# Pipelined layer: convolution-GRU mixer, masked cross-attention, routed experts

A Trainium2 kernel in raw Bass, and a series of changes to it. Each change is traced through the code, then its result is given.

The kernel takes 16 groups of four sequences through three stages, and `pipeline` runs stage a for one group, b (cross-attention) for the group before it and c (experts) for the one before that. Each engine has its own instruction stream, and counting semaphores order the streams: `upto` and `whole` turn a group index and a place in the group into a threshold through `PER_GROUP`. In stage b TensorE projects keys, values and queries into PSUM banks, ScalarE copies out the even projections and VectorE the odd ones. For each of eight score steps ScalarE copies `maskb` into both `score_banks` (`sE` and `sO`), TensorE adds the scores with `start=False`, VectorE takes the row maximum, and ScalarE takes the exponential. `sE` and `sO` also serve as projection banks, and `sE` as a bank of the feed-forward product.

## The inputs

The reference program's inputs, by name, type and shape:

~~~text
x: float32 [64, 128, 128]
ctx_1024: float32 [64, 120, 128]
L0_attn_conv_dw_w: float32 [128, 1, 3]
L0_attn_conv_dw_b: float32 [128]
L0_attn_conv_pw_w: float32 [128, 128]
L0_attn_conv_pw_b: float32 [128]
L0_attn_conv_norm_g: float32 [128]
L0_attn_gru_norm_g: float32 [128]
L0_attn_gru_w: float32 [256, 128]
L0_attn_ff_norm_g: float32 [128]
L0_attn_ff_w1: float32 [512, 128]
L0_attn_ff_b1: float32 [512]
L0_attn_ff_w2: float32 [128, 512]
L0_attn_ff_b2: float32 [128]
L0_xattn_Wq: float32 [128, 1024]
L0_xattn_bq: float32 [1024]
L0_xattn_Wk: float32 [128, 1024]
L0_xattn_bk: float32 [1024]
L0_xattn_Wv: float32 [128, 1024]
L0_xattn_bv: float32 [1024]
L0_xattn_Wo: float32 [1024, 128]
L0_xattn_bo: float32 [128]
L0_ffn_gate_w: float32 [128, 16]
L0_ffn_gate_b: float32 [16]
L0_ffn_shared_wg: float32 [128, 64]
L0_ffn_shared_wu: float32 [128, 64]
L0_ffn_shared_wd: float32 [64, 128]
L0_ffn_experts_wg: float32 [16, 128, 64]
L0_ffn_experts_wu: float32 [16, 128, 64]
L0_ffn_experts_wd: float32 [16, 64, 128]
~~~

## The kernel

This version passes the check below. Parts that the changes do not touch are left out, as marked.

~~~python
from contextlib import ExitStack
import concourse.bass as bass
from concourse import mybir
ALU = mybir.AluOpType
ACT = mybir.ActivationFunctionType
F32 = mybir.dt.float32
BF16 = mybir.dt.bfloat16
U32 = mybir.dt.uint32
F32R = mybir.dt.float32r
AX_X = mybir.AxisListType.X
P = 128
T = 128
NSEQ = 64
SEQ = 4
G = NSEQ // SEQ
S = 120
H = 16
DK = 64
NCH = H * DK // P
E = 16
I = 64
F = 512
FCH = F // P
W = SEQ * T
SW = SEQ * S
PAIRS = 2 * SEQ
LAG = 2
RING = LAG + 1
RS = E + 2 * I
COLS = ["dw0", "dw1", "dw2", "dwb", "g_conv", "g_gru", "g_ff"] + [f"b1_{c}" for c in range(FCH)] + \
    [f"bq{j}" for j in range(NCH)] + [f"bk{j}" for j in range(NCH)] + [f"bv{j}" for j in range(NCH)]
ROWS = 3 * P + E
PER_GROUP = {
    "x_loaded": 16, "ctx_loaded": 16, "out0_stored": 16, "out1_stored": 16, "out2_stored": 16, "out3_stored": 16,
    "sums": 3, "floored": 3, "rms": 3, "normed": 3, "x_bpw": 1, "x_bff": 1, "x_all": 1,
    "a_bank": 14, "normT": 3, "normT_lo": 2, "conv2": 1, "conv1": 1, "conv0": 1, "mixed": 1,
    "gate_tanh": 1, "hid_tanh": 1, "keep": 1, "keep0": 1, "inp": 1, "sig": 1, "cand": 1, "drive": 1, "scan": 1,
    "gru_sum": 1, "gelu": 4, "mixer": 2,
    "ln1_stats": 4, "ln1_mv": 4, "ln1_eps": 1, "ln1_rstd": 1, "ln1_out": 4, "x1T_hi": 1, "x1T": 1, "x1_bo": 1,
    "ctx_hi": 1, "ctx_split": 1, "proj": 24, "proj_act": 12, "proj_dve": 12, "masked": 16, "scores": 16, "negmax": 16, "probs": 16,
    "probsT": 16, "probsT_sb": 16, "rinv": 16, "normal": 16, "pv": 8, "headsT_sb": 8,
    "wo": 4, "attn_sum": 4, "ln2_stats": 4, "ln2_mv": 4, "ln2_eps": 4, "ln2_rstd": 4, "ln2_out": 4,
    "x2T": 1, "x2T_hi": 1, "x2T_sb": 1, "rs": 2, "logits": 2, "route_tanh": 1, "route_sig": 1, "top": 4, "top_at": 4,
    "top_f": 1, "top_sum": 1, "top_rec": 1, "top_w": 1, "one0": 1, "one1": 1, "w0": 1, "w1": 1, "gates": 1,
    "sh_tanh": 2, "sh_gate": 2, "sh_act": 2, "shT": 1, "shT_sb": 1,
    "eg": 8, "eu": 8, "e_tanh": 8, "e_gate": 8, "e_act": 8, "e_weighted": 8, "eT": 8, "eT_sb": 8,
    "down": 4, "moe_sum": 4, "ln3_stats": 4, "ln3_mv": 4, "ln3_eps": 4, "ln3_rstd": 4, "ln3_out": 4,
}
SPLIT = ["gru", "ff1", "wk", "wv", "wq", "wrs", "wg", "wu"]
LATE_LOADS = ["wk", "wv", "wq", "ff2", "wo", "wrs", "wg", "wu", "wd", "wsd"]
ONCE = ["waits_held", "mixer_weights", *[f"{n}_in" for n in LATE_LOADS], "w_hi", "w_lo", "ident", "identb", "mask0", "mask", "iota", "iotaf", "ones", "gammas", "bq8", "powers", "pads"]
A_USE = {n: k for k, n in enumerate(
    ["T0", "pw", "T1", "gate", "hid", "Th", "T2"] + [f"up{k}" for k in range(FCH)] + ["ff2_0", "ff2_1", "Tx1"])}
def layer_kernel(nc, x, ctxT, w_pw, w_gru, w_ff1, w_ff2, cols, rows, w_q, w_k, w_v, w_o, w_g, w_u, w_rs, w_d, w_sd, out):
    with ExitStack() as ctx:
        def sb(name, shape, dt=F32):
            return ctx.enter_context(nc.sbuf_tensor(name, shape, dt))
        sem = {n: ctx.enter_context(nc.semaphore(n)) for n in [*PER_GROUP, *ONCE]}
        def later(g):
            return not (isinstance(g, int) and g == 0)
        def upto(name, g, k=0):
            return g * PER_GROUP[name] + (k + 1) * (16 if name.endswith(("loaded", "stored")) else 1)
        def whole(name, g):
            return g * PER_GROUP[name] + PER_GROUP[name]
        def settle(eng):
            eng.sem_inc(sem["waits_held"], 1)
        def pair(name, shape):
            return sb(f"{name}_hi", shape, F32R), sb(f"{name}_lo", shape, F32R)
# ... lines 69 to 111 left out
        def bank(name):
            return ctx.enter_context(nc.psum_tensor(name, [P, 512], F32))
# ... lines 114 to 120 left out
        ff2_banks = [sE, ma]
        score_banks = [sE, sO]
        def seqs(ap, n=SEQ):
            return ap.rearrange("p (b n) -> p b n", b=n)
        def c_(name, n=1):
            k = COLS.index(name)
            return col[:, k:k + n]
        brow = {"pw": row[:, 0:P], "ff2": row[:, P:2 * P], "bo": row[:, 2 * P:3 * P], "gate": row[:, 3 * P:3 * P + E]}
        def over_seqs(ap):
            return ap.unsqueeze(1).to_broadcast([P, SEQ, ap.shape[1]])
        def staged(name, src):
            return raw[name], src
        mixer_loads = [(col[:], cols), (row[:], rows.to_broadcast([P, ROWS])), (pw[:], w_pw),
                       staged("gru", w_gru), staged("ff1", w_ff1)]
        MIXER_WEIGHTS = 16 * len(mixer_loads)
        late_loads = {"wk": staged("wk", w_k), "wv": staged("wv", w_v), "wq": staged("wq", w_q),
                      "ff2": (ff2[:], w_ff2), "wo": (wo[:], w_o),
                      "wrs": staged("wrs", w_rs), "wg": staged("wg", w_g), "wu": staged("wu", w_u), "wd": (wd[:], w_d), "wsd": (wsd[:], w_sd)}
        block = ctx.enter_context(nc.Block())
        def pipeline(eng, body):
            body(0, None, None)
            body(1, 0, None)
            body(2, 1, 0)
            with eng.Fori(2, G - 1) as i:
                body(i + 1, i, i - 1)
            body(None, G - 1, G - 2)
            body(None, None, G - 1)
        @block.sync
        def _(sp):
            for dst, src in mixer_loads:
                sp.dma_start(dst, src).then_inc(sem["mixer_weights"], 16)
            def body(a, b, c):
                if a is not None:
                    for n in ("sums", "normed", "x_bpw", "x_bff"):
                        if later(a):
                            sp.wait_ge(sem[n], upto(n, a - 1, 0))
                        settle(sp)
                    sp.dma_start(xt[:], x[bass.ds(a * SEQ, SEQ)].rearrange("b t d -> t b d")).then_inc(sem["x_loaded"], 16)
                    if later(a):
                        sp.wait_ge(sem["ctx_split"], whole("ctx_split", a - 1))
                    settle(sp)
                    sp.dma_start(cT[:], ctxT[bass.ds(a, 1)].rearrange("o d s -> d (o s)")).then_inc(sem["ctx_loaded"], 16)
                    if not later(a):
                        for n in LATE_LOADS:
                            dst, src = late_loads[n]
                            sp.dma_start(dst, src).then_inc(sem[f"{n}_in"], 16)
                if c is not None:
                    for q in range(SEQ):
                        sp.wait_ge(sem["ln3_out"], upto("ln3_out", c, q))
                        settle(sp)
                        sp.dma_start(out[bass.ds(c * SEQ + q, 1)].rearrange("b t d -> (b t) d"),
                                     y[:, q, :]).then_inc(sem[f"out{q}_stored"], 16)
            pipeline(sp, body)
            for q in range(SEQ):
                sp.wait_ge(sem[f"out{q}_stored"], whole(f"out{q}_stored", G - 1))
        @block.tensor
        def _(pe):
            mm = nc.tensor.matmul
            pe.wait_ge(sem["mixer_weights"], MIXER_WEIGHTS)
            pe.wait_ge(sem["ident"], 1)
            def turn(dst, src):
                return nc.tensor.transpose(dst, src, ident[0:src.shape[0], 0:src.shape[0]])
            def product(dst, lhsT, rhs):
                mm(dst, lhsT[0], rhs[0], start=True, stop=False)
                mm(dst, lhsT[0], rhs[1], start=False, stop=False)
                return mm(dst, lhsT[1], rhs[0], start=False, stop=True)
            def cols_of(operand, lo, hi):
                return [part[:, lo:hi] for part in operand]
            def a_norm_T(a, n):
                pe.wait_ge(sem["normed"], upto("normed", a, n))
                if n == 0:
                    if later(a):
                        pe.wait_ge(sem["x1T"], whole("x1T", a - 1))
                elif n == 1:
                    pe.wait_ge(sem["mixed"], upto("mixed", a))
                else:
                    pe.wait_ge(sem["gru_sum"], upto("gru_sum", a))
                for q in range(SEQ):
                    ins = turn(ma[:, q * P:(q + 1) * P], xn[:, q, :])
                ins.then_inc(sem["a_bank"], 1)
            def a_pw(a):
                pe.wait_ge(sem["conv0"], upto("conv0", a))
                pe.wait_ge(sem["normT"], upto("normT", a, 0))
                for q in range(SEQ):
                    ins = mm(ma[:, q * P:(q + 1) * P], cv[:, q, :], pw[:], start=True, stop=True)
                ins.then_inc(sem["a_bank"], 1)
            def a_gate(a):
                if not later(a):
                    pe.wait_ge(sem["w_lo"], SPLIT.index("gru") + 1)
                pe.wait_ge(sem["normT_lo"], upto("normT_lo", a, 0))
                product(ma[:], cols_of(split["gru"], P, 2 * P), cols_of(nT, 0, W)).then_inc(sem["a_bank"], 1)
            def a_hid(a):
                pe.wait_ge(sem["gate_tanh"], upto("gate_tanh", a))
                product(ma[:], cols_of(split["gru"], 0, P), cols_of(nT, 0, W)).then_inc(sem["a_bank"], 1)
# ... lines 215 to 220 left out
            def a_ff1(a, f, c=None):
# ... lines 222 to 225 left out
                elif f == 1:
                    pe.wait_ge(sem["proj_act"], upto("proj_act", a, 1))
                elif f == 2:
                    pe.wait_ge(sem["proj_dve"], upto("proj_dve", a, 1))
                elif c is not None:
                    pe.wait_ge(sem["eT_sb"], upto("eT_sb", c, 6))
# ... lines 232 to 242 left out
            def a_x1_T(a):
                for q in range(SEQ):
                    pe.wait_ge(sem["ln1_out"], upto("ln1_out", a, q))
                    ins = turn(ma[:, q * P:(q + 1) * P], x1[:, q, :])
                ins.then_inc(sem["a_bank"], 1)
            def proj_free(b, n):
# ... lines 249 to 256 left out
                elif n < 2:
                    if later(b):
                        pe.wait_ge(sem["probs"], upto("probs", b - 1, 14 + n))
                elif n < 6:
                    if later(b):
                        pe.wait_ge(sem["probsT_sb"], upto("probsT_sb", b - 1, 14 + n - 4))
                else:
                    if later(b):
                        pe.wait_ge(sem["attn_sum"], whole("attn_sum", b - 1))
            def b_project(b, lo, hi):
                for n in range(lo, hi):
                    proj_free(b, n)
                    dst = proj_banks[n]
                    kind, j = projections[n]
                    if n == 0:
                        pe.wait_ge(sem["ctx_split"], whole("ctx_split", b))
                    if j == 0 and not later(b):
                        pe.wait_ge(sem["w_lo"], SPLIT.index(f"w{kind}") + 1)
                    if kind == "v":
                        q, half = j // 2, (j % 2) * 512
                        ins = product(dst[0:S, :], cols_of(cS, q * S, (q + 1) * S), cols_of(split["wv"], half, half + 512))
                    elif kind == "k":
                        ins = product(dst[:, 0:SW], cols_of(split["wk"], j * P, (j + 1) * P), cols_of(cS, 0, SW))
                    else:
                        if j == 0:
                            pe.wait_ge(sem["x1T"], whole("x1T", b))
                        ins = product(dst[:], cols_of(split["wq"], j * P, (j + 1) * P), cols_of(x1T, 0, W))
                    ins.then_inc(sem["proj"], 1)
            def b_scores(b, p):
                q, half = p // 2, p % 2
                if p == 0:
                    pe.wait_ge(sem["proj_act"], upto("proj_act", b, 14 // 2))
                    pe.wait_ge(sem["proj_dve"], upto("proj_dve", b, 15 // 2))
                elif p == 1:
                    pe.wait_ge(sem["proj_act"], upto("proj_act", b, 18 // 2))
                    pe.wait_ge(sem["proj_dve"], upto("proj_dve", b, 19 // 2))
                pe.wait_ge(sem["masked"], upto("masked", b, 2 * p + 1))
                for i in range(4):
                    j = 4 * half + i
                    for r in range(2):
                        ins = mm(score_banks[r][:, i * S:(i + 1) * S], qT[r * DK:(r + 1) * DK, j, q * T:(q + 1) * T],
                                 kT[r * DK:(r + 1) * DK, j, q * S:(q + 1) * S], start=False, stop=True,
                                 skip_group_check=True)
                        if i == 3:
                            ins.then_inc(sem["scores"], 1)
            def b_probs_T(b, p):
                for r in range(2):
                    if p:
                        pe.wait_ge(sem["probsT_sb"], upto("probsT_sb", b, 2 * p - 2 + r))
                    elif r == 0:
                        pe.wait_ge(sem["proj_dve"], upto("proj_dve", b, 23 // 2))
                    else:
                        pe.wait_ge(sem["proj_dve"], upto("proj_dve", b, 21 // 2))
                    pe.wait_ge(sem["normal"], upto("normal", b, 2 * p + r))
                    for i in range(4):
                        ins = turn((t0, t1)[r][0:S, i * T:(i + 1) * T], pr[:, p % RING, r, i, :])
                    ins.then_inc(sem["probsT"], 1)
            def b_pv(b, p):
# ... lines 315 to 320 left out
                else:
                    pe.wait_ge(sem["proj_act"], whole("proj_act", b))
                    pe.wait_ge(sem["proj_dve"], whole("proj_dve", b))
                for k in range(8):
                    h, r = 8 * half + k, k % 2
# ... lines 326 to 381 left out
            def c_down(c, q):
# ... lines 383 to 386 left out
                for j in range(E // 2):
                    mm(m1[:, 0:P], eT[:, j, :], wd[:, j, :], start=(j == 0), stop=False)
                mm(m1[:, 0:P], sT[:, q * T:(q + 1) * T], wsd[:], start=False, stop=True).then_inc(sem["down"], 1)
            def body(a, b, c):
                A, B, C = a is not None, b is not None, c is not None
# ... lines 392 to 410 left out
                for s in range(PAIRS + LAG):
# ... lines 412 to 432 left out
                    if A and s == 8:
                        a_norm_T(a, 2)
                    if C and s < PAIRS:
                        c_up(c, s)
                    if A:
                        if s == 1:
                            a_pw(a)
                        elif s == 3:
                            a_norm_T(a, 1)
                        elif s == 4:
                            a_gate(a)
                        elif s == 6:
                            a_scan_T(a)
                        elif s == 8:
                            b_project(a, 2, 4)
                        elif s == 9:
                            a_ff1(a, 3, c)
                    if B and s > LAG and odd:
                        b_wo(b, (s - LAG) // 2)
            pipeline(pe, body)
        @block.scalar
        def _(act):
            f = nc.scalar.activation
            act.wait_ge(sem["gammas"], 1)
            act.wait_ge(sem["bq8"], 1)
            act.wait_ge(sem["mask"], 1)
            def w_high(names):
                for n in names:
                    if n in LATE_LOADS:
                        act.wait_ge(sem[f"{n}_in"], 16)
                    f(split[n][0][:], raw[n], ACT.Copy).then_inc(sem["w_hi"], 1)
            act.wait_ge(sem["mixer_weights"], MIXER_WEIGHTS)
            w_high(SPLIT[0:2])
            def a_sums(a, n):
                src = (xt, xm, xg)[n]
                if n == 0:
                    act.wait_ge(sem["x_loaded"], whole("x_loaded", a))
                    if later(a):
                        act.wait_ge(sem["floored"], whole("floored", a - 1))
                else:
                    act.wait_ge(sem[("mixed", "gru_sum")[n - 1]], upto(("mixed", "gru_sum")[n - 1], a))
                    act.wait_ge(sem["floored"], upto("floored", a, n - 1))
                if n:
                    act.wait_ge(sem["a_bank"], upto("a_bank", a, A_USE[f'T{n - 1}']))
# ... lines 477 to 481 left out
            def a_norm(a, n):
                act.wait_ge(sem["a_bank"], upto("a_bank", a, A_USE[f'T{n}']))
                gamma = c_(("g_conv", "g_gru", "g_ff")[n])
                if n == 0:
                    if later(a):
                        act.wait_ge(sem["conv0"], upto("conv0", a - 1))
                    dst = xc[:, :, 2:T + 2]
                else:
                    if n == 1:
                        if later(a):
                            act.wait_ge(sem["a_bank"], upto("a_bank", a - 1, A_USE['up3']))
                    else:
                        act.wait_ge(sem["a_bank"], upto("a_bank", a, A_USE['hid']))
                    dst = seqs(nT[0][:])
                f(dst, seqs(ma[:]), ACT.Identity, scale=gamma).then_inc(sem["normT"], 1)
            def a_conv(a):
                act.wait_ge(sem["normT"], upto("normT", a, 0))
                if later(a):
                    act.wait_ge(sem["a_bank"], upto("a_bank", a - 1, A_USE['pw']))
                f(cv[:], xc[:, :, 2:T + 2], ACT.Identity, scale=c_("dw2"), bias=c_("dwb")).then_inc(sem["conv2"], 1)
            def a_gate(a):
                act.wait_ge(sem["a_bank"], upto("a_bank", a, A_USE['gate']))
                if later(a):
                    act.wait_ge(sem["scan"], upto("scan", a - 1))
                f(gin[:], ma[:], ACT.Tanh, scale=0.5).then_inc(sem["gate_tanh"], 1)
            def a_hid(a):
                act.wait_ge(sem["a_bank"], upto("a_bank", a, A_USE['hid']))
                if later(a):
                    act.wait_ge(sem["drive"], upto("drive", a - 1))
                f(hin[:], ma[:], ACT.Tanh, scale=0.5).then_inc(sem["hid_tanh"], 1)
# ... lines 512 to 517 left out
            def a_x1T(a):
                act.wait_ge(sem["a_bank"], upto("a_bank", a, A_USE['Tx1']))
                if later(a):
                    act.wait_ge(sem["proj"], whole("proj", a - 1))
                f(x1T[0][:], ma[:], ACT.Copy).then_inc(sem["x1T_hi"], 1)
            def b_project(b, lo, hi):
                for n in range(lo, hi):
                    if n % 2:
                        continue
                    act.wait_ge(sem["proj"], upto("proj", b, n))
                    src = proj_banks[n]
                    kind, j = projections[n]
                    if n == 12 and not later(b):
                        act.wait_ge(sem["w_lo"], len(SPLIT))
                    if n == 0:
                        if later(b):
                            act.wait_ge(sem["scores"], whole("scores", b - 1))
                    if n == 8:
                        if later(b):
                            act.wait_ge(sem["pv"], whole("pv", b - 1))
                    if kind == "v":
                        ins = f(vv[:, j // 2, (j % 2) * 512:(j % 2) * 512 + 512], src[0:S, :], ACT.Copy)
                    elif kind == "k":
                        ins = f(kT[:, j, :], src[:, 0:SW], ACT.Identity, bias=c_(f"bk{j}"))
                    else:
                        ins = f(qT[:, j, :], src[:], ACT.Identity, bias=c_(f"bq{j}"), scale=DK ** -0.5)
                    ins.then_inc(sem["proj_act"], 1)
            def b_mask(b, p, r):
                if p:
                    act.wait_ge(sem["probs"], upto("probs", b, 2 * (p - 1) + r))
                elif r:
                    act.wait_ge(sem["proj_dve"], upto("proj_dve", b, 13 // 2))
                else:
                    act.wait_ge(sem["proj_act"], upto("proj_act", b, 12 // 2))
                f(seqs(score_banks[r][:, 0:4 * S]), maskb[:].unsqueeze(1).to_broadcast([P, 4, S]),
                  ACT.Copy).then_inc(sem["masked"], 1)
            def b_probs(b, p, r):
                if p >= RING:
                    act.wait_ge(sem["probsT"], upto("probsT", b, 2 * (p - RING) + 1))
                else:
                    if later(b):
                        former = max(m for m in range(PAIRS) if m % RING == p)
                        act.wait_ge(sem["probsT"], upto("probsT", b - 1, 2 * former + 1))
                act.wait_ge(sem["negmax"], upto("negmax", b, 2 * p + r))
                for i in range(4):
                    ins = f(pr[:, p % RING, r, i, :], score_banks[r][:, i * S:(i + 1) * S], ACT.Exp,
                            bias=nm[:, p % 2, r, i:i + 1], accum_out=rsum[:, p % 2, r, i, :])
                ins.then_inc(sem["probs"], 1)
            def c_x2T(c):
                act.wait_ge(sem["x2T"], upto("x2T", c))
                if later(c):
                    act.wait_ge(sem["eu"], whole("eu", c - 1))
                f(x2T[0][:], m0[:], ACT.Copy).then_inc(sem["x2T_hi"], 1)
            def c_router(c):
                act.wait_ge(sem["logits"], upto("logits", c, 1))
                f(rt[:], lg[:], ACT.Tanh, scale=0.5).then_inc(sem["route_tanh"], 1)
            def c_shared(c):
                for k, src in enumerate((m1, m0)):
                    act.wait_ge(sem["rs"], upto("rs", c, k))
                    if k == 0:
                        if later(c):
                            act.wait_ge(sem["shT"], whole("shT", c - 1))
                    v = seqs(src[:, 0:2 * RS], 2)[:, :, E:E + I]
                    f(ash[:, 2 * k:2 * k + 2, :], v, ACT.Tanh, scale=0.5).then_inc(sem["sh_tanh"], 1)
            def c_sharedT(c):
                act.wait_ge(sem["shT"], upto("shT", c))
                if later(c):
                    act.wait_ge(sem["down"], whole("down", c - 1))
                f(sT[:], m1[0:I, :], ACT.Copy).then_inc(sem["shT_sb"], 1)
            def c_tanh(c, n):
                act.wait_ge(sem["eg"], upto("eg", c, n))
                if n:
                    act.wait_ge(sem["e_act"], upto("e_act", c, n - 1))
                elif later(c):
                    act.wait_ge(sem["e_act"], whole("e_act", c - 1))
                f(et[:], m0[:], ACT.Tanh, scale=0.5).then_inc(sem["e_tanh"], 1)
            def c_actT(c, q):
                if q:
                    act.wait_ge(sem["down"], upto("down", c, q - 1))
                for k, src in enumerate((m0, m1)):
                    act.wait_ge(sem["eT"], upto("eT", c, 2 * q + k))
                    f(eT[:, 4 * k:4 * k + 4, :], seqs(src[:]), ACT.Copy).then_inc(sem["eT_sb"], 1)
            def body(a, b, c):
                A, B, C = a is not None, b is not None, c is not None
                if B:
                    b_project(b, 4, 6)
                if C:
                    c_x2T(c)
                if A:
                    a_sums(a, 0)
                if B:
                    b_project(b, 6, 8)
                if B:
                    b_project(b, 8, 9)
                    a_x1T(b)
                if C:
                    c_shared(c)
                if B:
                    b_project(b, 9, 13)
                if C:
                    c_router(c)
                if B:
                    b_project(b, 13, 15)
                    b_mask(b, 0, 0)
                    b_mask(b, 0, 1)
                    b_project(b, 15, 18)
                    b_probs(b, 0, 0)
                    b_project(b, 18, 20)
                if C:
                    c_sharedT(c)
                if B:
                    b_probs(b, 0, 1)
                    b_mask(b, 1, 0)
                    b_mask(b, 1, 1)
                if A:
                    a_norm(a, 0)
                for s in range(PAIRS + LAG):
                    even = s > 1 and s % 2 == 0
                    if C and even:
                        c_actT(c, s // 2 - 1)
                    if B and 0 < s < PAIRS:
                        b_probs(b, s, 0)
                    if C and s < PAIRS and s % 2:
                        c_tanh(c, s)
                    if B and s == 1:
                        b_project(b, 22, 23)
                    if B and 0 < s < PAIRS:
                        b_probs(b, s, 1)
                        if s < PAIRS - 1:
                            b_mask(b, s + 1, 0)
                            b_mask(b, s + 1, 1)
                    if B and s == 0:
                        b_project(b, 20, 21)
                    if C and s < PAIRS and s % 2 == 0:
                        c_tanh(c, s)
                    if A:
                        if s == 0:
                            a_conv(a)
                        elif s == 2:
                            a_sums(a, 1)
                            if not later(a):
                                w_high(SPLIT[2:5])
                        elif s == 3:
                            a_norm(a, 1)
                        elif s == 4:
                            a_gate(a)
                        elif s == 5:
                            a_hid(a)
                        elif s == 7:
# ... lines 667 to 669 left out
                        elif s == 8:
                            b_project(a, 0, 2)
                            a_norm(a, 2)
                            b_project(a, 2, 4)
                        elif s == 9:
                            for k in range(FCH):
# ... lines 676 to 678 left out
        def _(dve):
            V = nc.vector
# ... lines 681 to 708 left out
            def a_x1_low(a):
                dve.wait_ge(sem["x1T_hi"], upto("x1T_hi", a))
                if later(a):
                    dve.wait_ge(sem["proj"], whole("proj", a - 1))
                V.tensor_tensor(x1T[1][:], ma[:], x1T[0][:].bitcast(F32), ALU.subtract).then_inc(sem["x1T"], 1)
            def a_conv(a):
                dve.wait_ge(sem["conv2"], upto("conv2", a))
                V.scalar_tensor_tensor(cv[:], xc[:, :, 1:T + 1], c_("dw1"), cv[:], ALU.mult, ALU.add).then_inc(sem["conv1"], 1)
                dve.wait_ge(sem["conv1"], upto("conv1", a))
                V.scalar_tensor_tensor(cv[:], xc[:, :, 0:T], c_("dw0"), cv[:], ALU.mult, ALU.add).then_inc(sem["conv0"], 1)
            def a_mixed(a):
                dve.wait_ge(sem["a_bank"], upto("a_bank", a, A_USE['pw']))
                dve.wait_ge(sem["x_bpw"], upto("x_bpw", a))
                V.tensor_tensor(xm[:], seqs(ma[:]), xm[:], ALU.add).then_inc(sem["mixed"], 1)
            def a_gru_keep(a):
                dve.wait_ge(sem["gate_tanh"], upto("gate_tanh", a))
                V.tensor_scalar(keep[:], seqs(gin[:]), -0.5, 0.5, ALU.mult, ALU.add).then_inc(sem["keep"], 1)
                dve.wait_ge(sem["keep"], upto("keep", a))
                V.tensor_scalar(gin[:], gin[:], 0.5, 0.5, ALU.mult, ALU.add).then_inc(sem["inp"], 1)
                V.memset(keep[:, :, 0:1], 0.0).then_inc(sem["keep0"], 1)
# ... lines 729 to 743 left out
            def a_gru_sum(a):
                dve.wait_ge(sem["a_bank"], upto("a_bank", a, A_USE['Th']))
                if later(a):
                    dve.wait_ge(sem["x_all"], upto("x_all", a - 1))
                V.tensor_tensor(xg[:], seqs(ma[:]), xm[:], ALU.add).then_inc(sem["gru_sum"], 1)
            def a_mixer(a):
                dve.wait_ge(sem["x_all"], upto("x_all", a))
                for k in range(2):
                    two = slice(2 * k, 2 * k + 2)
                    dve.wait_ge(sem["a_bank"], upto("a_bank", a, A_USE[f'ff2_{k}']))
                    V.tensor_tensor(xz[:, two, :], seqs(ff2_banks[k][:])[:, two, :], xz[:, two, :], ALU.add).then_inc(sem["mixer"], 1)
                    dve.wait_ge(sem["mixer"], upto("mixer", a, k))
                    for q in (2 * k, 2 * k + 1):
# ... lines 757 to 761 left out
            def a_ln1(a):
# ... lines 763 to 767 left out
                for q in range(SEQ):
                    V.tensor_scalar(x1[:, q, :], xz[:, q, :], mv1[:, q, 0:1], rs1[:, q:q + 1],
                                    ALU.subtract, ALU.mult).then_inc(sem["ln1_out"], 1)
            def b_project(b, lo, hi):
                for n in range(lo, hi):
                    if n % 2 == 0:
                        continue
                    dve.wait_ge(sem["proj"], upto("proj", b, n))
                    src = proj_banks[n]
                    kind, j = projections[n]
                    if n == 13 and not later(b):
                        dve.wait_ge(sem["w_lo"], len(SPLIT))
                    if n == 1:
                        if later(b):
                            dve.wait_ge(sem["scores"], whole("scores", b - 1))
                    if n == 9:
                        if later(b):
                            dve.wait_ge(sem["pv"], whole("pv", b - 1))
                    if kind == "v":
                        ins = V.tensor_copy(vv[:, j // 2, (j % 2) * 512:(j % 2) * 512 + 512], src[0:S, :])
                    elif kind == "k":
                        ins = V.tensor_scalar(kT[:, j, :], src[:, 0:SW], c_(f"bk{j}"), None, ALU.add)
                    else:
                        ins = V.tensor_scalar(qT[:, j, :], src[:], DK ** -0.5, c_(f"bq{j}"), ALU.mult, ALU.add)
                    ins.then_inc(sem["proj_dve"], 1)
            def b_max(b, p):
                for r in range(2):
                    dve.wait_ge(sem["scores"], upto("scores", b, 2 * p + r))
                    V.tensor_reduce(nm[:, p % 2, r, :], seqs(score_banks[r][:, 0:4 * S]), AX_X, ALU.max,
                                    negate=True).then_inc(sem["negmax"], 1)
            def b_probs_T(b, p):
                if p:
# ... lines 800 to 803 left out
                for k in range(2):
                    dve.wait_ge(sem["probsT"], upto("probsT", b, 2 * p + k))
                    V.tensor_copy(pT[:, 4 * k:4 * k + 4, :], seqs((t0, t1)[k][0:S, :])).then_inc(sem["probsT_sb"], 1)
            def b_recips(b, p, r):
                dve.wait_ge(sem["probs"], upto("probs", b, 2 * p + r))
                V.reciprocal(ri[:, p % 2, r, :, :], rsum[:, p % 2, r, :, :]).then_inc(sem["rinv"], 1)
            def b_heads_T(b, p):
# ... lines 811 to 828 left out
            def b_ln2(b, q):
                dve.wait_ge(sem["ln2_rstd"], upto("ln2_rstd", b, q))
                if later(b):
                    dve.wait_ge(sem["x2T"], whole("x2T", b - 1))
                V.tensor_scalar(x2[:, q, :], xa[:], mv2[:, 0:1], rs2[:], ALU.subtract, ALU.mult).then_inc(sem["ln2_out"], 1)
            def c_x2_low(c):
                dve.wait_ge(sem["x2T_hi"], upto("x2T_hi", c))
                if later(c):
                    dve.wait_ge(sem["eu"], whole("eu", c - 1))
                V.tensor_tensor(x2T[1][:], m0[:], x2T[0][:].bitcast(F32), ALU.subtract).then_inc(sem["x2T_sb"], 1)
            def c_logits(c):
                for k, src in enumerate((m1, m0)):
                    dve.wait_ge(sem["sh_tanh"], upto("sh_tanh", c, k))
                    V.tensor_tensor(lg[:, 2 * k:2 * k + 2, :], seqs(src[:, 0:2 * RS], 2)[:, :, 0:E],
                                    brow["gate"].unsqueeze(1).to_broadcast([P, 2, E]), ALU.add).then_inc(sem["logits"], 1)
            def c_shared(c):
                for k, src in enumerate((m1, m0)):
                    dve.wait_ge(sem["sh_tanh"], upto("sh_tanh", c, k))
                    v = seqs(src[:, 0:2 * RS], 2)
                    sl = slice(2 * k, 2 * k + 2)
                    V.scalar_tensor_tensor(ash[:, sl, :], ash[:, sl, :], 1.0, v[:, :, E:E + I], ALU.add, ALU.mult).then_inc(sem["sh_gate"], 1)
                    dve.wait_ge(sem["sh_gate"], upto("sh_gate", c, k))
                    V.scalar_tensor_tensor(ash[:, sl, :], ash[:, sl, :], 0.5, v[:, :, E + I:RS],
                                           ALU.mult, ALU.mult).then_inc(sem["sh_act"], 1)
# ... lines 853 to 863 left out
            def c_gates(c):
# ... lines 865 to 878 left out
                for o, w, k in ((o0, q0, 0), (o1, q1, 1)):
                    dve.wait_ge(sem[f"one{k}"], upto(f"one{k}", c))
                    V.tensor_tensor(w[:], o[:], tw[:, :, k:k + 1].to_broadcast([P, SEQ, E]), ALU.mult).then_inc(sem[f"w{k}"], 1)
                dve.wait_ge(sem["w0"], upto("w0", c))
                dve.wait_ge(sem["w1"], upto("w1", c))
# ... lines 884 to 907 left out
            def c_ln3(c, q):
                dve.wait_ge(sem["ln3_rstd"], upto("ln3_rstd", c, q))
                if later(c):
                    dve.wait_ge(sem[f"out{q}_stored"], upto(f"out{q}_stored", c - 1))
                V.tensor_scalar(y[:, q, :], ys[:], mv3[:, 0:1], rs3[:], ALU.subtract, ALU.mult).then_inc(sem["ln3_out"], 1)
            def body(a, b, c):
                A, B, C = a is not None, b is not None, c is not None
# ... lines 915 to 994 left out
        def _(pool):
            GP = nc.gpsimd
            GP.memset(ident[:], 0.0).then_inc(sem["ones"], 1)
            GP.memset(maskb[:], 0.0).then_inc(sem["mask0"], 1)
            pool.wait_ge(sem["ones"], 1)
            GP.affine_select(out=ident[:], in_=ident[:], pattern=[[-1, P]], compare_op=ALU.not_equal, fill=1.0,
                             base=0, channel_multiplier=1).then_inc(sem["ident"], 1)
            pool.wait_ge(sem["ident"], 1)
            GP.tensor_copy(identb[:], ident[:]).then_inc(sem["identb"], 1)
            pool.wait_ge(sem["mask0"], 1)
            GP.affine_select(out=maskb[:], in_=maskb[:], pattern=[[-1, S]], compare_op=ALU.is_ge, fill=-1e10,
                             base=0, channel_multiplier=1).then_inc(sem["mask"], 1)
            GP.iota(iota_i[:], pattern=[[1, E]], base=0, channel_multiplier=0).then_inc(sem["iota"], 1)
            pool.wait_ge(sem["powers"], 2)
            pool.wait_ge(sem["mixer_weights"], MIXER_WEIGHTS)
            def w_low(names):
                for n in names:
                    pool.wait_ge(sem["w_hi"], SPLIT.index(n) + 1)
                    GP.tensor_tensor(split[n][1][:], raw[n], split[n][0][:].bitcast(F32), ALU.subtract).then_inc(sem["w_lo"], 1)
            w_low(SPLIT[0:2])
            def b_context(b):
                pool.wait_ge(sem["ctx_loaded"], whole("ctx_loaded", b))
                if later(b):
                    pool.wait_ge(sem["proj"], whole("proj", b - 1))
                settle(pool)
                GP.tensor_copy(cS[0][:], cT[:]).then_inc(sem["ctx_hi"], 1)
                pool.wait_ge(sem["ctx_hi"], upto("ctx_hi", b))
                GP.tensor_tensor(cS[1][:], cT[:], cS[0][:].bitcast(F32), ALU.subtract).then_inc(sem["ctx_split"], 1)
            def a_normed(a, n):
                src = (xt, xm, xg)[n]
# ... lines 1025 to 1029 left out
                else:
                    if later(a):
                        pool.wait_ge(sem["a_bank"], upto("a_bank", a - 1, A_USE['T2']))
                GP.tensor_tensor(xn[:], src[:], rr[:].unsqueeze(2).to_broadcast([P, SEQ, P]), ALU.mult).then_inc(sem["normed"], 1)
            def a_residuals(a):
                if later(a):
# ... lines 1036 to 1040 left out
            def a_all(a):
                pool.wait_ge(sem["gru_sum"], upto("gru_sum", a))
                pool.wait_ge(sem["x_bff"], upto("x_bff", a))
                GP.tensor_tensor(xz[:], xz[:], xg[:], ALU.add).then_inc(sem["x_all"], 1)
            def a_ln1(a):
                pool.wait_ge(sem["ln1_mv"], whole("ln1_mv", a))
                GP.tensor_tensor(ve1[:], mv1[:, :, 1], eps[:], ALU.add).then_inc(sem["ln1_eps"], 1)
                pool.wait_ge(sem["ln1_eps"], upto("ln1_eps", a))
                GP.tensor_tensor(rs1[:], ve1[:], power[:], ALU.pow).then_inc(sem["ln1_rstd"], 1)
            def a_x1_bo(a):
                pool.wait_ge(sem["ln1_out"], whole("ln1_out", a))
                if later(a):
                    pool.wait_ge(sem["attn_sum"], whole("attn_sum", a - 1))
                GP.tensor_tensor(x1b[:], x1[:], over_seqs(brow["bo"]), ALU.add).then_inc(sem["x1_bo"], 1)
            def b_normal(b, p, r):
                pool.wait_ge(sem["rinv"], upto("rinv", b, 2 * p + r))
                GP.tensor_tensor(pr[:, p % RING, r, :, :], pr[:, p % RING, r, :, :],
                                 ri[:, p % 2, r, :, :].to_broadcast([P, 4, S]), ALU.mult).then_inc(sem["normal"], 1)
            def ln(g, q, n, mv, ve, rs):
                pool.wait_ge(sem[f"ln{n}_mv"], upto(f"ln{n}_mv", g, q))
                GP.tensor_tensor(ve[:], mv[:, 1:2], eps[:, 0:1], ALU.add).then_inc(sem[f"ln{n}_eps"], 1)
                pool.wait_ge(sem[f"ln{n}_eps"], upto(f"ln{n}_eps", g, q))
                GP.tensor_tensor(rs[:], ve[:], power[:, 0:1], ALU.pow).then_inc(sem[f"ln{n}_rstd"], 1)
# ... lines 1064 to 1075 left out
            def body(a, b, c):
                A, B, C = a is not None, b is not None, c is not None
                if B:
                    a_ln1(b)
                if A:
                    a_normed(a, 0)
                if B:
                    a_x1_bo(b)
                if A:
                    a_residuals(a)
                for s in range(PAIRS + LAG):
                    odd = s % 2
                    if B and s < PAIRS:
                        b_normal(b, s, 0)
                    if C and odd and s < PAIRS:
                        c_weight(c, s)
                    if B and s < PAIRS:
                        b_normal(b, s, 1)
                    if C and s > 1 and not odd:
                        ln(c, s // 2 - 1, 3, mv3, ve3, rs3)
                    if C and not odd and s < PAIRS:
                        c_weight(c, s)
                    if B and s > LAG and odd:
                        ln(b, (s - LAG) // 2, 2, mv2, ve2, rs2)
                    if A:
                        if s == 2:
                            a_normed(a, 1)
                            if not later(a):
                                w_low(SPLIT[2:5])
                        elif s == 4:
                            b_context(a)
                        elif s == 7:
                            a_normed(a, 2)
                            a_all(a)
                            if not later(a):
                                w_low(SPLIT[5:])
            pipeline(pool, body)
def kernel(**inputs):
# ... lines 1114 to 1117 left out
    L, X, M = "L0_attn_", "L0_xattn_", "L0_ffn_"
    def chunks(v):
        return v.reshape(-1, P, *v.shape[1:]).swapaxes(0, 1)
# ... lines 1121 to 1140 left out
    for name, v in laid.items():
        arrays[f"in_{name}"] = np.ascontiguousarray(v)
        aps[name] = nc.dram_tensor(f"in_{name}", v.shape, F32, kind="ExternalInput").ap()
    aps["out"] = nc.dram_tensor("out_y", [NSEQ, T, P], F32, kind="ExternalOutput").ap()
# ... lines 1145 to 1148 left out
~~~

## The check

Each version is built for the chip and then run in the instruction-level simulator with its race detector on. The run must end, and the outputs must be finite and agree with the reference within bounds. A version can fail by a data race (a PSUM bank conflict among them), a semaphore race, a deadlock, NaN or inf, wrong values, a read of memory that it has not written, or a refusal by the build. The simulator fills memory that was never written with NaN and refuses most reads of bytes that still belong to an earlier tile.

## Change 1, to the kernel above

~~~diff
--- before.py
+++ after.py
@@ -37,7 +37,7 @@
     "gate_tanh": 1, "hid_tanh": 1, "keep": 1, "keep0": 1, "inp": 1, "sig": 1, "cand": 1, "drive": 1, "scan": 1,
     "gru_sum": 1, "gelu": 4, "mixer": 2,
     "ln1_stats": 4, "ln1_mv": 4, "ln1_eps": 1, "ln1_rstd": 1, "ln1_out": 4, "x1T_hi": 1, "x1T": 1, "x1_bo": 1,
-    "ctx_hi": 1, "ctx_split": 1, "proj": 24, "proj_act": 12, "proj_dve": 12, "masked": 16, "scores": 16, "negmax": 16, "probs": 16,
+    "ctx_hi": 1, "ctx_split": 1, "proj": 24, "proj_act": 12, "proj_dve": 12, "scores": 16, "negmax": 16, "probs": 16,
     "probsT": 16, "probsT_sb": 16, "rinv": 16, "normal": 16, "pv": 8, "headsT_sb": 8,
     "wo": 4, "attn_sum": 4, "ln2_stats": 4, "ln2_mv": 4, "ln2_eps": 4, "ln2_rstd": 4, "ln2_out": 4,
     "x2T": 1, "x2T_hi": 1, "x2T_sb": 1, "rs": 2, "logits": 2, "route_tanh": 1, "route_sig": 1, "top": 4, "top_at": 4,
@@ -141,7 +141,7 @@
             body(0, None, None)
             body(1, 0, None)
             body(2, 1, 0)
-            with eng.Fori(2, G - 1) as i:
+            for i in range(2, G - 1):
                 body(i + 1, i, i - 1)
             body(None, G - 1, G - 2)
             body(None, None, G - 1)
@@ -178,6 +178,8 @@
             mm = nc.tensor.matmul
             pe.wait_ge(sem["mixer_weights"], MIXER_WEIGHTS)
             pe.wait_ge(sem["ident"], 1)
+            pe.wait_ge(sem["identb"], 1)
+            pe.wait_ge(sem["mask"], 1)
             def turn(dst, src):
                 return nc.tensor.transpose(dst, src, ident[0:src.shape[0], 0:src.shape[0]])
             def product(dst, lhsT, rhs):
@@ -290,7 +292,11 @@
                 elif p == 1:
                     pe.wait_ge(sem["proj_act"], upto("proj_act", b, 18 // 2))
                     pe.wait_ge(sem["proj_dve"], upto("proj_dve", b, 19 // 2))
-                pe.wait_ge(sem["masked"], upto("masked", b, 2 * p + 1))
+                if p:
+                    pe.wait_ge(sem["probs"], upto("probs", b, 2 * p - 1))
+                for r in range(2):
+                    mm(score_banks[r][:, 0:4 * S], identb[:], maskb[:].unsqueeze(1).to_broadcast([P, 4, S]),
+                       start=True, stop=False, skip_group_check=True)
                 for i in range(4):
                     j = 4 * half + i
                     for r in range(2):
@@ -455,7 +461,6 @@
             f = nc.scalar.activation
             act.wait_ge(sem["gammas"], 1)
             act.wait_ge(sem["bq8"], 1)
-            act.wait_ge(sem["mask"], 1)
             def w_high(names):
                 for n in names:
                     if n in LATE_LOADS:
@@ -617,18 +622,13 @@
                 if C:
                     c_router(c)
                 if B:
-                    b_project(b, 13, 15)
-                    b_mask(b, 0, 0)
-                    b_mask(b, 0, 1)
-                    b_project(b, 15, 18)
+                    b_project(b, 13, 18)
                     b_probs(b, 0, 0)
                     b_project(b, 18, 20)
                 if C:
                     c_sharedT(c)
                 if B:
                     b_probs(b, 0, 1)
-                    b_mask(b, 1, 0)
-                    b_mask(b, 1, 1)
                 if A:
                     a_norm(a, 0)
                 for s in range(PAIRS + LAG):
@@ -643,9 +643,6 @@
                         b_project(b, 22, 23)
                     if B and 0 < s < PAIRS:
                         b_probs(b, s, 1)
-                        if s < PAIRS - 1:
-                            b_mask(b, s + 1, 0)
-                            b_mask(b, s + 1, 1)
                     if B and s == 0:
                         b_project(b, 20, 21)
                     if C and s < PAIRS and s % 2 == 0:
~~~

The change replaces ScalarE's `b_mask` copies and the `masked` semaphore with TensorE matmuls of `identb` and `maskb` that open each accumulation in `score_banks`, and unrolls the `Fori` loop in Python. Two things are to be checked: whether every earlier reader of `score_banks` has finished before the mask matmul writes, and whether the score matmuls with `start=False` add onto the mask in every column.

For `p == 0` TensorE waits for `upto("proj_act", b, 14 // 2)` and `upto("proj_dve", b, 15 // 2)`, eight increments each within the group. ScalarE copies out the even projections and VectorE the odd ones, so numbers 12 and 13, the ones `b_mask` waits for at `p == 0`, are included; TensorE wrote both itself after `proj_free`, so it already follows the readers before them. For `p` from 1 to 7 it waits for 16·b + 2p on `probs`, which takes both `b_probs(b, p - 1, r)`. Each of those waits for `negmax`, so the reads of `b_max` are over too. The earlier readers of both banks have finished.

The mask matmul has `start=True` and writes 128 partitions and columns 0 to 479, which sets the written-bits there. Per bank, four `start=False` matmuls cover 0-119, 120-239, 240-359 and 360-479 once each. The Trainium skill, "PSUM — Partial Sum Buffer", states that matmuls complete in program order and add where the bit is set. Since `identb` is an identity, every column holds one mask plus one score. `pe.wait_ge(sem["identb"], 1)` and `pe.wait_ge(sem["mask"], 1)` order both operands.

Verdict: it passes the check.

Result: the version passed the check.

## Change 2, on top of change 1

~~~diff
--- before.py
+++ after.py
@@ -141,7 +141,7 @@
             body(0, None, None)
             body(1, 0, None)
             body(2, 1, 0)
-            for i in range(2, G - 1):
+            with eng.Fori(2, G - 1) as i:
                 body(i + 1, i, i - 1)
             body(None, G - 1, G - 2)
             body(None, None, G - 1)
@@ -178,8 +178,6 @@
             mm = nc.tensor.matmul
             pe.wait_ge(sem["mixer_weights"], MIXER_WEIGHTS)
             pe.wait_ge(sem["ident"], 1)
-            pe.wait_ge(sem["identb"], 1)
-            pe.wait_ge(sem["mask"], 1)
             def turn(dst, src):
                 return nc.tensor.transpose(dst, src, ident[0:src.shape[0], 0:src.shape[0]])
             def product(dst, lhsT, rhs):
@@ -547,15 +545,6 @@
                     else:
                         ins = f(qT[:, j, :], src[:], ACT.Identity, bias=c_(f"bq{j}"), scale=DK ** -0.5)
                     ins.then_inc(sem["proj_act"], 1)
-            def b_mask(b, p, r):
-                if p:
-                    act.wait_ge(sem["probs"], upto("probs", b, 2 * (p - 1) + r))
-                elif r:
-                    act.wait_ge(sem["proj_dve"], upto("proj_dve", b, 13 // 2))
-                else:
-                    act.wait_ge(sem["proj_act"], upto("proj_act", b, 12 // 2))
-                f(seqs(score_banks[r][:, 0:4 * S]), maskb[:].unsqueeze(1).to_broadcast([P, 4, S]),
-                  ACT.Copy).then_inc(sem["masked"], 1)
             def b_probs(b, p, r):
                 if p >= RING:
                     act.wait_ge(sem["probsT"], upto("probsT", b, 2 * (p - RING) + 1))
~~~

The change restores the `Fori` loop, deletes the uncalled `b_mask`, and drops TensorE's startup waits on `identb` and `mask`. Two things are to be checked: whether TensorE's remaining waits order the GpSimd writes of `identb` and `maskb` before the first mask matmul in `b_scores`, and whether the `probs` threshold in `b_scores` is right when the group index is the loop register.

GpSimd issues the copy into `identb`, the `affine_select` on `maskb`, and then `w_low(SPLIT[0:2])`, whose first subtraction raises `w_lo` to 1. TensorE's `a_gate` waits for `SPLIT.index("gru") + 1`, which is 1, when `a` is 0. That happens in `body(0, None, None)`, where `b` is None; scoring starts with `b` = 0 in `body(1, 0, None)`. The Trainium skill, "GPSIMD Engine Reference", states that an instruction completes only when all eight cores are done, and each core takes its instructions in order. `w_lo` at 1 therefore means that both operands have been written before the first mask matmul.

In the loop `i` runs over 2 to 14 and `b` is `i`. `upto("probs", b, 2 * p - 1)` becomes 16·i + 2p. Each group raises `probs` 16 times, twice per `p`, and the two peeled groups 0 and 1 supply the 32 that stand when `i` is 2. The threshold names the second `b_probs` of step `p - 1` on every trip. `later` is true for a register, as it must be for groups from 2 on.

Verdict: it passes the check.

Result: the version passed the check.

## Change 3, to the kernel above

~~~diff
--- before.py
+++ after.py
@@ -543,12 +543,8 @@
                         ins = f(qT[:, j, :], src[:], ACT.Identity, bias=c_(f"bq{j}"), scale=DK ** -0.5)
                     ins.then_inc(sem["proj_act"], 1)
             def b_mask(b, p, r):
-                if p:
-                    act.wait_ge(sem["probs"], upto("probs", b, 2 * (p - 1) + r))
-                elif r:
+                if p == 0 and r == 1:
                     act.wait_ge(sem["proj_dve"], upto("proj_dve", b, 13 // 2))
-                else:
-                    act.wait_ge(sem["proj_act"], upto("proj_act", b, 12 // 2))
                 f(seqs(score_banks[r][:, 0:4 * S]), maskb[:].unsqueeze(1).to_broadcast([P, 4, S]),
                   ACT.Copy).then_inc(sem["masked"], 1)
             def b_probs(b, p, r):
@@ -614,20 +610,20 @@
                     c_shared(c)
                 if B:
                     b_project(b, 9, 13)
+                    b_mask(b, 0, 0)
                 if C:
                     c_router(c)
                 if B:
                     b_project(b, 13, 15)
-                    b_mask(b, 0, 0)
                     b_mask(b, 0, 1)
                     b_project(b, 15, 18)
                     b_probs(b, 0, 0)
+                    b_mask(b, 1, 0)
                     b_project(b, 18, 20)
                 if C:
                     c_sharedT(c)
                 if B:
                     b_probs(b, 0, 1)
-                    b_mask(b, 1, 0)
                     b_mask(b, 1, 1)
                 if A:
                     a_norm(a, 0)
@@ -637,6 +633,8 @@
                         c_actT(c, s // 2 - 1)
                     if B and 0 < s < PAIRS:
                         b_probs(b, s, 0)
+                        if s < PAIRS - 1:
+                            b_mask(b, s + 1, 0)
                     if C and s < PAIRS and s % 2:
                         c_tanh(c, s)
                     if B and s == 1:
@@ -644,7 +642,6 @@
                     if B and 0 < s < PAIRS:
                         b_probs(b, s, 1)
                         if s < PAIRS - 1:
-                            b_mask(b, s + 1, 0)
                             b_mask(b, s + 1, 1)
                     if B and s == 0:
                         b_project(b, 20, 21)
~~~

The change issues the `b_mask` calls for `score_banks[0]` earlier and removes the waits in `b_mask` on `probs` and `proj_act`. Two things are to be checked: whether all reads of a score bank, ScalarE's own in `b_project` and `b_probs` included, are ordered before `b_mask` overwrites it, and whether `masked` reaching `2 * p + 1` in `upto` still means that both banks are masked.

`b_project(b, 9, 13)` on ScalarE ends with `n` = 12, which reads its projection bank and raises `proj_act` to 7 in group 0. The deleted branch waited for `upto("proj_act", b, 12 // 2)`, that same 7, before writing `score_banks[0]`: projection 12 is the previous content of `sE`. Now `b_mask(b, 0, 0)` follows directly and, with `p == 0` and `r` = 0, takes no wait. Being next in the queue is issue order. The Trainium skill, "ScalarE: Activation LUTs", states that back-to-back ACTIVATEs overlap by about 93 ns. The write into `sE` is therefore unordered against the read of projection 12.

`masked` is raised for (0, 0), (0, 1), (1, 0), (1, 1) and then for both banks of steps 2 to 7, 16 per group and in that order. Reaching 2p + 2 in the group still means that both banks of step `p` are masked.

The removed `probs` wait leaves the same gap between `b_probs(b, p - 1, r)` and `b_mask(b, p, r)`. It is met later, since `b_mask(b, 0, 0)` is the first mask write.

Verdict: it fails with a data race.

Result: the version failed with a data race.

~~~text
RaceCondition: Single-core race (core 0)
WRITE(sE) without proper synchronization with prior op READ(sE) which is Activation instruction #42, but this WRITE is only synchronized with Activation instructions through #40.
Prior Instruction I-2992 : ACT Activation wait:S[w_lo]>=8 out=[dt.float32@qT_set:[[4096, 128], [1, 512]]] in=[dt.float32@sE_set:[[512, 128], [1, 512]], dt.float32@col_set+11:[[35, 128], [1, 1]], 0.125, 0] func=ActivationFunctionType.Identity  update:S[proj_act]++1
Current Instruction I-2993 : ACT Activation out=[dt.float32@sE_set:[[512, 128], [1, 480]]] in=[dt.bfloat16@mask_b_set:[[120, 128], [0, 4], [1, 120]], 0, 1, 0] func=ActivationFunctionType.Copy  update:S[masked]++1
~~~
